# A change to a kernel

A Trainium2 kernel in raw Bass. Each change is traced through the code before it is run; then its result is given, and at the end why.

## The kernel

This version passes the check below. Parts that the changes do not touch are left out, as marked.

~~~python
from contextlib import ExitStack
from math import log, pi
import numpy as np
import concourse.bass as bass
from concourse import mybir
LAYERS = (0, 1, 2, 3, 4, 5, 6, 7)
F32 = mybir.dt.float32
BF16 = mybir.dt.bfloat16
F16 = mybir.dt.float16
I32 = mybir.dt.int32
ALU = mybir.AluOpType
ACT = mybir.ActivationFunctionType
AXX = mybir.AxisListType.X
P = 128
B, S, D = 4, 1024, 128
NT = B * S // P
GROUP = 4
GT = GROUP * P
# ... lines 19 to 23 left out
        self.eng, self.sem, self.n = eng, sem, 0
    def do(self, ins):
        ins.then_inc(self.sem, 1)
        self.n += 1
    def sync(self):
        self.eng.wait_ge(self.sem, self.n)
    def step(self, ins):
        self.do(ins)
        self.sync()
    def restart(self):
        if self.n:
            self.sync()
            self.eng.sem_clear(self.sem)
        self.n = 0
class Core:
    def __init__(self, nc, ctx, dram):
        self.nc, self.ctx, self.dram = nc, ctx, dram
# ... lines 41 to 44 left out
        self.XT = self.sb("XT", [P, B * S])
        self.ident = self.sb("ident", [P, P])
        self.ident16 = self.sb("ident16", [P, P], BF16)
        self.mhalf = self.sb("mhalf", [P, P])
        self.ones_row = self.sb("ones_row", [1, P])
        self.psum = ctx.enter_context(nc.psum_tensor("psum", [P, 8, 512], F32))
# ... lines 51 to 56 left out
    def sb(self, name, shape, dt=F32, ctx=None):
        return (ctx or self.ctx).enter_context(self.nc.sbuf_tensor(name, shape, dt))
    def sem(self, name):
        if self.layer_sems is None:
            return self.ctx.enter_context(self.nc.semaphore(name))
        self.layer_sems.append(self.sem_ctx.enter_context(self.nc.semaphore(name)))
        return self.layer_sems[-1]
# ... lines 64 to 76 left out
def layer_norm(k, tag, twice=False, affine=None, affine_in=None, place=None):
# ... lines 78 to 86 left out
    ctx = k.layer_ctx
# ... lines 88 to 96 left out
    halves = [slice(h * NT // 2, (h + 1) * NT // 2) for h in range(2)]
# ... lines 98 to 100 left out
        for at in halves:
# ... lines 102 to 143 left out
    def scalar(a):
# ... lines 145 to 155 left out
        for g in range(NG):
# ... lines 157 to 160 left out
            dst = k.XT[:, g * GT:(g + 1) * GT]
# ... lines 162 to 173 left out
    k.add(vector=vector, tensor=tensor, scalar=scalar, gpsimd=gpsimd)
# ... lines 175 to 182 left out
    last = count // 2 - 1
# ... lines 184 to 186 left out
def sine_ffn(k):
    nc, d, ctx = k.nc, k.dram, k.layer_ctx
# ... lines 189 to 193 left out
    b2 = k.sb("sf_b2", [1, GT], ctx=ctx)
# ... lines 195 to 200 left out
    w_in, own, pre, presin, coef_in = (k.sem(f"sf_{n}") for n in ("w_in", "own", "pre", "presin", "coef_in"))
# ... lines 202 to 217 left out
        body(0, 0, 0, first=True)
# ... lines 219 to 257 left out
        def body(n, i, g, first=False):
# ... lines 259 to 280 left out
    def scalar(a):
# ... lines 282 to 288 left out
        def take_sine(n, g, f):
            a.wait_ge(frac[f], n + 1)
            a.wait_ge(gated[f], n + 1)
            nc.scalar.activation(sn[f][:, :], r[f][:, :], ACT.Sin, scale=6.283185).then_inc(sine[f], 1)
# ... lines 293 to 295 left out
        def body(n, i, g, first=False):
# ... lines 297 to 327 left out
    k.add(sync=sync, vector=vector, scalar=scalar, tensor=tensor)
def delta_net(k):
    nc, d, ctx = k.nc, k.dram, k.layer_ctx
    H = d["L0_attn_Wb"].shape[1]
    HD = D // H
    C = P // B
    HC = C // 2
    NCH = S // C
    Q = 4
# ... lines 337 to 352 stand in the diff
        at = arena[:, place[0]:place[0] + size]
# ... lines 354 to 399 stand in the diff
    var_in, root_in, norm_in, aff_in, om_in, back_in, x_in = map(sem, ("var_in", "root_in", "norm_in", "aff_in", "om_in", "back_in", "x_in"))
    layer = k.layers
    XTc = k.XT[:, :].rearrange("p (c b t) -> p c b t", c=NCH, b=B)
    xt = layer_norm(k, "dn", place=lambda i, g: XTc[:, g * (NCH // 2):(g + 1) * (NCH // 2), bass.ds(i, 1), :].rearrange("p c o t -> p c (o t)"))
    bank = lambda n: k.psum[:, n, :]
    WS, XB = 4, 7
    def sync(s):
        if layer:
# ... lines 408 to 428 stand in the diff
            s.dma_start(macro(Tt[m % 2]), of_macro(tst, m)).then_inc(t_loaded[m % 2], 16)
# ... lines 430 to 436 stand in the diff
            for b in range(B):
                dst = om[b, m * P:(m + 1) * P, :].rearrange("(q t) e -> t q e", q=Q)
                s.dma_start(dst, O[m % 2][b * C:(b + 1) * C, :, :]).then_inc(om_in, 16)
            s.wait_ge(om_in, B * 16 * (m + 1))
            if m >= 2:
                s.wait_ge(x_in, m - 1)
            s.dma_start(back[m % 2], om[:, m * P:(m + 1) * P, :].rearrange("b p e -> p b e")).then_inc(back_in, 16)
# ... lines 444 to 477 stand in the diff
            if y == 0:
                t.wait_ge(t_loaded[m % 2], 16 * (m // 2 + 1))
                if c:
                    t.wait_ge(wt_out, c)
# ... lines 482 to 488 stand in the diff
        def turn_w(c):
            t.wait_ge(xa_out, c + 1)
            nc.tensor.transpose(k.psum[:, XB, 2 * D:3 * D], X[c % 3][:, 0, :], k.ident[:, :]).then_inc(wt_in, 1)
# ... lines 492 to 499 left out
        def to_state(c, y):
            m, q = c // Q, c % Q
            t.wait_ge(v_in, 2 * c + y + 1)
            if q == 0 and y == 0:
                t.wait_ge(km_in, 2 * (m + 1))
# ... lines 505 to 517 left out
        def present(c, y):
# ... lines 519 to 522 left out
                    t.wait_ge(p_loaded[m % 2], 16 * (m // 2 + 1))
            for h in range(y * HP, (y + 1) * HP):
# ... lines 525 to 531 stand in the diff
        t.wait_ge(w_in, 64)
        for g in range(2):
            t.wait_ge(xt[g], NG // 2 + 1)
        for m in range(M + 2):
# ... lines 536 to 547 stand in the diff
            turn_w(c) if c == 0 else None
        for c in range(NCH):
# ... lines 550 to 559 left out
            if c < NCH - 2:
                solved_part(c + 2, 0)
            to_state(c, 1)
            if c < NCH - 2:
                solved_part(c + 2, 1)
        for y in range(2):
# ... lines 566 to 614 stand in the diff
                a.wait_ge(v_in, 2 * (c - 2))
            nc.scalar.copy(X[c % 3].rearrange("p y (h e) -> p h y e", h=H),
                           k.psum[:, XB, 0:2 * D].rearrange("p (h y e) -> p h y e", h=H, y=2)).then_inc(xa_out, 1)
        def turned(c):
# ... lines 619 to 621 left out
            nc.scalar.copy(Wt[c % 2], k.psum[:, XB, 2 * D:3 * D]).then_inc(wt_out, 1)
        def outputs(m):
# ... lines 624 to 626 left out
            nc.scalar.copy(O[m % 2].rearrange("p q e -> p (q e)"), bank(5 + m % 2)).then_inc(o_out, 1)
        solution(0)
# ... lines 629 to 634 stand in the diff
                outputs(c // Q - 1)
            if c < NCH - 2:
                solution(c + 2)
# ... lines 638 to 694 stand in the diff
        def affine(m):
            o = O[m % 2]
            p.wait_ge(norm_in, m + 1)
            c_.step(nc.gpsimd.tensor_tensor(o, o, lnw[:, :].unsqueeze(1).to_broadcast([P, Q, D]), ALU.mult))
            c_.step(nc.gpsimd.tensor_tensor(o, o, lnb[:, :].unsqueeze(1).to_broadcast([P, Q, D]), ALU.add))
            c_.restart()
            p.sem_inc(aff_in, 1)
        def add(m):
            p.wait_ge(back_in, 16 * (m + 1))
            xs = k.X[:, :, :].rearrange("p (b m) e -> p b m e", b=B)[:, :, m, :]
            nc.gpsimd.tensor_tensor(xs, xs, back[m % 2], ALU.add).then_inc(x_in, 1)
        half_keys(0)
        half_keys(1)
        for m in range(M):
            roots(m)
            affine(m)
            if m < M - 2:
# ... lines 712 to 714 left out
        add(M - 1)
        p.wait_ge(x_in, M)
# ... lines 717 to 759 stand in the diff
                v.wait_ge(xa_out, c + 1)
            nc.vector.tensor_tensor(V[y], X[c % 3][:, 1, :], k.psum[:, WS, 0:D], ALU.subtract).then_inc(v_in, 1)
# ... lines 762 to 767 left out
        def join(c, y):
            if y == 0:
# ... lines 770 to 772 left out
                nc.vector.tensor_scalar(Vs[c % 2], V[0], upper_half[:, 0:1], None, ALU.mult).then_inc(low_v, 1)
# ... lines 774 to 776 left out
            nc.vector.scalar_tensor_tensor(Vs[c % 2], V[1], upper_half[:, 1:2], Vs[c % 2], ALU.mult, ALU.add).then_inc(vs_in, 1)
# ... lines 778 to 790 left out
        def normalise(m):
            z = m % 2
            v.wait_ge(root_in, m + 1)
            for q in range(Q):
                c_.do(nc.vector.tensor_scalar(O[z][:, q, :], O[z][:, q, :], mv[z][:, q, 0:1], root[z][:, q:q + 1], ALU.subtract, ALU.mult))
# ... lines 796 to 813 stand in the diff
                if c >= Q and c % Q == 2 and y == 0:
                    normalise(c // Q - 1)
        measure(M - 1)
        normalise(M - 1)
    k.add(sync=sync, vector=vector, scalar=scalar, tensor=tensor, gpsimd=gpsimd)
def channel_mix(k):
    nc, d, ctx = k.nc, k.dram, k.layer_ctx
# ... lines 821 to 823 left out
    part = [k.sb(f"cm_part{q}", [P, GT], ctx=ctx) for q in range(2)]
# ... lines 825 to 829 left out
    w_in, own, a_own = (k.sem(f"cm_{n}") for n in ("w_in", "own", "a_own"))
    mix_in = [k.sem(f"cm_mix_in{g}") for g in range(2)]
    rk = [k.free_sem(f"cm_rk{g}") for g in range(2)]
    acted = [k.free_sem(f"cm_acted{g}") for g in range(2)]
# ... lines 834 to 837 left out
    def sync(s):
        if layer:
            s.wait_ge(k.layer_done, layer)
        for dst, src in ((wr, "cm_wr"), (wk, "cm_wk"), (wv, "cm_wv"), (mu, "cm_mu")):
            s.dma_start(dst[:, :], d[src]).then_inc(w_in, 16)
# ... lines 843 to 909 left out
    k.add(sync=sync, vector=vector, scalar=scalar, tensor=tensor)
def dense_experts(k):
    nc, d, ctx = k.nc, k.dram, k.layer_ctx
# ... lines 913 to 919 left out
    lg, pr, w = (k.sb(f"de_{n}", [P, NT, E], ctx=ctx) for n in ("lg", "pr", "w"))
# ... lines 921 to 923 left out
    w_in, own, centred, exped, weighed, a_own = (k.sem(f"de_{n}") for n in ("w_in", "own", "centred", "exped", "weighed", "a_own"))
# ... lines 925 to 940 left out
        for dst, src in ((gw, "L1_ffn_gate_w"), (gb, "de_gb"), (ew, "de_ew"), (eb, "L1_ffn_expert_b")):
# ... lines 942 to 1012 left out
    def vector(v):
# ... lines 1014 to 1021 left out
        wide = lambda x: x[:, :].unsqueeze(2).to_broadcast([P, NT, E])
# ... lines 1023 to 1063 left out
    k.add(sync=sync, vector=vector, scalar=scalar, tensor=tensor, gpsimd=gpsimd)
def test_time_mlp(k):
    nc, d, ctx = k.nc, k.dram, k.layer_ctx
# ... lines 1067 to 1069 left out
    T = P // B
    NCH = S // T
    SWEEPS = 3
    R = 3 * P
# ... lines 1074 to 1092 left out
    b1, b2 = ws[:, D:D + 1], ws[:, D + 1:D + 2]
    bank = lambda n: k.psum[:, n, :]
    PREP, HB, PB, YB, QB, DB, TB, WB = range(8)
    w_in = k.sem("tt_w_in")
# ... lines 1097 to 1102 left out
        for dst, src in ((wkv, "L1_attn_W_KV"), (wq, "L1_attn_W_Q"), (w0, "tt_w0"), (earlier, "tt_earlier"), (ones, "tt_ones")):
# ... lines 1104 to 1322 left out
    q_psum, hq, sq, a_q, yq = ([k.sem(f"tt_{n}{g}") for g in range(2)] for n in ("q_psum", "hq", "sq", "a_q", "yq"))
# ... lines 1324 to 1386 left out
    k.add(sync=sync, vector=vector, scalar=scalar, tensor=tensor, gpsimd=gpsimd)
# ... lines 1388 to 1390 left out
    def of(self, per, add=0, by=1):
# ... lines 1392 to 1396 left out
def attention(k, tag, H, HD, blocked):
    nc, d, ctx = k.nc, k.dram, k.layer_ctx
# ... lines 1399 to 1401 left out
    NTB = S // P
# ... lines 1403 to 1420 left out
    parts = {n: [k.sb(f"{tag}_p{n}{g}", [P, 3, GT], BF16, ctx=ctx) for g in range(2)] for n in "qk"}
# ... lines 1422 to 1439 left out
    stk = {n: nc.dram_tensor(f"{tag}_{n}stk", (N, KR, S), BF16, kind="Internal").ap() for n in "qk"}
    bank = lambda n: k.psum[:, n, :]
# ... lines 1442 to 1444 left out
    w_in, ready, own, p_own, v_done = map(mk, ("w_in", "ready", "own", "p_own", "v_done"))
# ... lines 1446 to 1456 left out
    if blocked:
        xt = layer_norm(k, tag)
        n_w = 4
        O = k.XT
# ... lines 1461 to 1466 left out
    def heads(eng, body):
        for c in range(first_heads):
            body(Head(0, c), c)
        with eng.Fori(0, rounds) as i:
            for c in range(first_heads, first_heads + 3):
                body(Head(i, c), None)
        for c in range(N - last_heads, N):
            body(Head(0, c), c)
    def ring(n, at):
        which = 0 if n.c == 0 and at < 10 else -1
        slot = (17 * n.c + at + which) % 3
        back = 17 * n.c + at + which - 3
# ... lines 1479 to 1486 left out
    def sync(s):
# ... lines 1488 to 1500 left out
        with s.Fori(0, B) as i:
            for g in range(2):
                s.wait_ge(split[g], i + 1)
                k.plain(s)
                for n in "qk":
                    for blk, part in enumerate(order[n]):
                        dst = stk[n][bass.ds(i * H, H), blk * HD:(blk + 1) * HD, g * GT:(g + 1) * GT]
# ... lines 1508 to 1511 left out
        def load(n):
            b = n.c % 3
            for t_, dst in (("q", qs), ("k", ks)):
                src = stk[t_][bass.ds(n.of(1), 1), :, :].rearrange("n r s -> (n r) s")
# ... lines 1516 to 1536 left out
    def tensor(t):
# ... lines 1538 to 1567 left out
        def key_scores(n, x_, h):
            b = n.c % 3
            slot, wait = ring(n, 2 * x_ + h + (x_ >= 5))
            if wait:
                t.wait_ge(*wait)
                k.plain(t)
            nc.tensor.matmul(bank(4 + slot), ks[b][K0:P, x_ * P:(x_ + 1) * P], qs[b][K0:P, h * HALF:(h + 1) * HALF],
                             start=True, stop=True).then_inc(st_in[h], 1)
# ... lines 1576 to 1598 left out
        def body(n, c):
            for x_ in range(NTB):
                if x_ == 0:
                    t.wait_ge(m_in[n.c % 3], n.third(48, 49))
                lead = n.at((x_ + LEAD) // NTB)
                r = (x_ + LEAD) % NTB
                ahead = c is None or lead.c < N
# ... lines 1606 to 1614 stand in the diff
                    values(n, (x_ - 3) // 2)
                if x_ == 4 and c != 0:
                    turn_out(n.at(-1), (n, 10))
        for R in range(LEAD):
            n = Head(0, R // NTB)
            if R % NTB == 0:
# ... lines 1621 to 1626 left out
    def scalar(a):
        with a.Fori(0, B) as i:
            for g in range(2):
# ... lines 1630 to 1632 left out
                for z, n in enumerate("qk"):
                    if blocked:
                        nc.scalar.copy(parts[n][g][:, 0, :], bank(3 * g + z)).then_inc(upper_in[g], 1)
                    else:
                        nc.scalar.activation(parts[n][g][:, 0, :], bank(3 * g + z), ACT.Identity, bias=bias[:, z:z + 1]).then_inc(upper_in[g], 1)
                a.wait_ge(rest_in[g], i + 2)
                k.plain(a)
                for n in "qk":
                    nc.scalar.copy(parts[n][g][:, 1, :], rest[n][g][:, :]).then_inc(middle_in[g], 1)
        def take_out(n):
# ... lines 1643 to 1646 left out
            nc.scalar.copy(oT[n.c % 3][:, :], bank(VB)).then_inc(oT_in, 1)
        def body(n, c):
            for x_ in range(NTB):
                for h in range(2):
                    slot, _ = ring(n, 2 * x_ + h + (x_ >= 5))
                    a.wait_ge(st_in[h], n.of(8, x_ + 1))
                    if c != 0 and x_ % 2 == 0 and h == 0:
                        a.wait_ge(pv, n.of(4, x_ // 2 - 3))
                    nc.scalar.activation(pt[2 * x_ + h][:, :], bank(4 + slot), ACT.Exp, scale=SCALE).then_inc(pt_in, 1)
# ... lines 1656 to 1670 left out
        c_ = Chain(p, p_own)
# ... lines 1672 to 1731 left out
    def vector(v):
        c_ = Chain(v, own)
# ... lines 1734 to 1740 left out
        with v.Fori(0, B) as i:
            for g in range(2):
                v.wait_ge(projected[g], i + 1)
                k.plain(v)
                src = bank(3 * g + 2).rearrange("p (m h e) -> p h m e", m=GROUP, h=H)
                dst = vall[:, bass.ds(i * H, H), g * GROUP:(g + 1) * GROUP, 0:HD]
# ... lines 1747 to 1763 left out
        def row_max(n, r):
# ... lines 1765 to 1772 left out
            src = k.psum[:, 2 * slot:2 * slot + 2, :].rearrange("p b s -> p (b s)")
# ... lines 1774 to 1788 left out
        def finish(n, at):
            g = n.c % 3
            slot, _ = ring(*at)
            osum = bank(4 + slot)[:, 0:NTB * V1].rearrange("p (r e) -> p r e", e=V1)
            v.wait_ge(turned, n.of(1, 2))
            if blocked:
# ... lines 1795 to 1798 left out
                dst = O[:, :].rearrange("p (r c) -> p r c", r=NTB)[:, :, bass.ds(n.of(HD), HD)]
            else:
# ... lines 1801 to 1804 left out
                dst = onorm[g][:, :, :]
# ... lines 1806 to 1819 left out
        for R in range(LEAD):
# ... lines 1821 to 1827 left out
    k.add(sync=sync, vector=vector, scalar=scalar, tensor=tensor, gpsimd=gpsimd)
    if blocked:
        project_out(k, tag, O, H, HD, all_done, 1)
def project_out(k, tag, O, H, HD, head_done, N):
    nc, d, ctx = k.nc, k.dram, k.layer_ctx
    NTB = S // P
# ... lines 1834 to 1836 left out
    w_in = k.sem(f"{tag}_ow_in")
# ... lines 1838 to 1887 left out
    k.add(sync=sync, vector=vector, scalar=scalar, tensor=tensor)
def routed_ffn(k):
    nc, d, ctx = k.nc, k.dram, k.layer_ctx
    E, _, HID = d["L3_ffn_w1"].shape
    G, KEEP, K = 4, 2, 2
    PAIR = NT * K
# ... lines 1894 to 1898 left out
    consts = k.sb("rf_consts", [P, G * G + E * E + PAIR + E * K * E + 2 + P], ctx=ctx)
# ... lines 1900 to 1904 left out
    tri4, tri8, pos, delta, half, ones = const(G * G), const(E * E), const(PAIR), const(E * K * E), const(2), const(P)
# ... lines 1906 to 1910 left out
    lg, pr, sc = (k.sb(f"rf_{n}", [P, NT, E], ctx=ctx) for n in ("lg", "pr", "sc"))
# ... lines 1912 to 1939 left out
    w_in, own, p_own, centred, exped, counted, counts, xg_in, table_ps, table_in, routed, zeroed, folded, hs_in, ht_ps, ht_in, last_ps = map(
        one, ("w_in", "own", "p_own", "centred", "exped", "counted", "counts", "xg_in", "table_ps", "table_in", "routed",
              "zeroed", "folded", "hs_in", "ht_ps", "ht_in", "last_ps"))
    staged, hid, sig, u_in, outp = pair("staged"), pair("hid"), pair("sig"), pair("u_in", True), pair("outp", True)
# ... lines 1944 to 1948 left out
    bank = lambda n: k.psum[:, n, :]
# ... lines 1950 to 1952 left out
        for dst, src in ((sw1, "rf_sw1"), (sw2, "rf_sw2"), (sw3, "rf_sw3"), (gw, "rf_gw"), (eb, "rf_eb"), (consts, "rf_consts")):
# ... lines 1954 to 2062 left out
    def vector(v):
# ... lines 2064 to 2086 left out
        wide = lambda x: x.unsqueeze(2).to_broadcast([P, NT, E])
# ... lines 2088 to 2101 left out
        flat = lambda x: x[:, :, :, :].rearrange("p n a b -> p n (a b)")
# ... lines 2103 to 2158 left out
    k.add(sync=sync, vector=vector, scalar=scalar, tensor=tensor, gpsimd=gpsimd)
BUILDERS = {7: routed_ffn, 4: lambda k: attention(k, "sa", 8, 16, False), 6: lambda k: attention(k, "ba", 16, 8, True),
            2: test_time_mlp, 3: dense_experts, 5: channel_mix, 0: delta_net, 1: sine_ffn}
def build(nc, dram, out):
    with ExitStack() as ctx:
        k = Core(nc, ctx, dram)
        stored = k.sem("stored")
        def halves(g):
            g.wait_ge(k.consts_in, 64)
            nc.gpsimd.tensor_copy(k.ident16[:, :], k.ident[:, :]).then_inc(k.ident16_in, 1)
        k.add(gpsimd=halves)
# ... lines 2170 to 2174 left out
        k.add(sync=load)
# ... lines 2176 to 2190 left out
        for n, which in enumerate(LAYERS):
# ... lines 2192 to 2211 left out
        k.add(sync=store)
        block = ctx.enter_context(nc.Block())
        @block.sync
        def _(s):
# ... lines 2216 to 2218 left out
        def _(t):
# ... lines 2220 to 2222 left out
        def _(a):
# ... lines 2224 to 2226 left out
        def _(v):
# ... lines 2228 to 2230 left out
        def _(g):
            for f in k.programs["gpsimd"]:
                f(g)
def lay_out(inputs):
# ... lines 2235 to 2239 left out
    col = lambda n: a[n].reshape(-1, P).T
    a["sf_cols"] = np.ascontiguousarray(np.stack([col("L0_ffn_b1"), col("L0_ffn_quantum_phases"),
                                                  col("L0_ffn_quantum_weights_real"), col("L0_ffn_quantum_weights_imag")], 1))
    a["sf_b2"] = np.tile(a["L0_ffn_b2"], GROUP)[None]
    a["dn_wqkv"] = np.concatenate([a[f"L0_attn_W{n}"] for n in "qkvb"], 1)
    a["dn_lnw"] = np.tile(a["L0_attn_ln_w"], (P, 1))
    a["dn_lnb"] = np.tile(a["L0_attn_ln_b"], (P, 1))
# ... lines 2247 to 2253 stand in the diff
    a["cm_mu"] = np.ascontiguousarray(np.stack([a["L2_ffn_mu_r"], a["L2_ffn_mu_k"]], 1))
    a["de_gb"] = np.tile(a["L1_ffn_gate_b"], GROUP)[None]
# ... lines 2256 to 2258 left out
    step = np.arange(P) % (P // B)
# ... lines 2260 to 2268 left out
    for tag, heads in (("sa", 8), ("ba", 16)):
        wide = D // heads + 1
# ... lines 2271 to 2274 left out
    E, G, K = 8, 4, 2
# ... lines 2276 to 2281 left out
    before = lambda n: np.tile((np.arange(n)[None, :] < np.arange(n)[:, None]).astype(f).reshape(-1), (P, 1))
# ... lines 2283 to 2285 left out
    half = np.stack([np.arange(P) < P // 2, np.arange(P) >= P // 2], 1)
# ... lines 2287 to 2300 left out
~~~

## The check

Each version is built for the chip and then run in the instruction-level simulator with its race detector on. The run must end, and the outputs must be finite and agree with the reference within bounds. A version can fail by a data race, a semaphore race, a deadlock, NaN or inf, wrong values, a read of memory that it has not written, or a refusal by the build. The simulator fills memory that was never written with NaN and refuses most reads of bytes that still belong to an earlier tile.

## Change 1, to the kernel above

~~~diff
--- before.py
+++ after.py
@@ -337,16 +337,20 @@
     M = NCH // Q
     HP = H // 2
     W = H * C
-    BLK = 2 * H
+    NB = M // 2
+    NC8 = NCH // NB
     wqkv = k.sb("dn_wqkv", [P, 3 * D + H], ctx=ctx)
     lnw = k.sb("dn_lnw", [P, D], ctx=ctx)
     lnb = k.sb("dn_lnb", [P, D], ctx=ctx)
-    consts = k.sb("dn_consts", [P, 2 * C + D + 4], ctx=ctx)
-    causal, own_heads = consts[:, 0:2 * C], consts[:, 2 * C:2 * C + D]
-    parity, upper_half = consts[:, 2 * C + D:2 * C + D + 2], consts[:, 2 * C + D + 2:2 * C + D + 4]
+    consts = k.sb("dn_consts", [P, C + D + 6], ctx=ctx)
+    causal, own_heads = consts[:, 0:C], consts[:, C:C + D]
+    parity, upper_half, upper_lane = (consts[:, C + D + 2 * j:C + D + 2 * j + 2] for j in range(3))
     R = k.sb("dn_R", [P, NCH, 2, D], ctx=ctx)
     QK = k.sb("dn_QK", [P, NCH, B, 2, C], ctx=ctx)
-    arena = k.sb("dn_arena", [P, C * W + 2 * BLK * HC * HC + BLK * (HC - 1) * (HC - 1)], ctx=ctx)
+    unit = k.XT[:, :].rearrange("p (c e) -> p c e", c=NCH)
+    SPACE = 2 * (2 * 2 * D + Q * D + 2 * Q * P + Q * W + Q * W // 2) + HC * HP * C + HP * (HC - 1) ** 2 + 2 * HP * HC * HC + \
+        2 * (2 * Q * W + 2 * Q * D + D + B * D + 2 * D) + 3 * 2 * D
+    arena = k.sb("dn_arena", [P, SPACE], ctx=ctx)
     place = [0]
     def take(*shape):
         size = int(np.prod(shape))
@@ -354,46 +358,47 @@
         place[0] += size
         names = "abcde"[:len(shape)]
         return at.rearrange(f"p ({' '.join(names)}) -> p {' '.join(names)}", **{n: s for n, s in zip(names, shape)}) if len(shape) > 1 else at
-    lanes = take(C, H, C)
-    L, Tl = take(BLK, HC, HC), take(BLK, HC, HC)
-    prod = take(BLK * (HC - 1) * (HC - 1))
-    place[0] = C * W
     sq, sig = [take(2, D) for _ in range(2)], [take(2, D) for _ in range(2)]
-    vs = take(2, D)
-    kpar = [take(Q, P) for _ in range(2)]
-    Pst, KKst = [take(Q, H, C) for _ in range(2)], [take(Q, H, C) for _ in range(2)]
-    place[0] = C * W
+    kraw = [take(Q, D) for _ in range(2)]
+    kpar = [take(Q, B, 2, C) for _ in range(2)]
+    place[0] = 0
+    back, O = [take(B, D) for _ in range(2)], [take(Q, D) for _ in range(2)]
+    place[0] = 2 * (2 * 2 * D + Q * D + 2 * Q * P)
+    Pst, KKst = [take(Q * B // 2, HP, C) for _ in range(2)], [take(Q * B // 2, HP, HC) for _ in range(2)]
+    L, Tl = take(HC, HP, HC), take(HC, HP, HC)
+    T32 = take(HC, HP, C)
+    prod = take(HP * (HC - 1) ** 2)
     Tt, Pm = [take(Q, H, C) for _ in range(2)], [take(Q, H, C) for _ in range(2)]
     Km = [[take(Q, D) for _ in range(2)] for _ in range(2)]
     X = [take(2, D) for _ in range(3)]
     Wt = [take(P) for _ in range(2)]
     state = [take(B, D) for _ in range(2)]
     V, Vs = [take(D) for _ in range(2)], [take(D) for _ in range(2)]
-    O, back = [take(Q, D) for _ in range(2)], [take(B, D) for _ in range(2)]
-    beta = [k.sb(f"dn_beta{z}", [P, 2 * H], ctx=ctx) for z in range(2)]
-    ss = [k.sb(f"dn_ss{z}", [P, 2 * H], ctx=ctx) for z in range(2)]
-    kscale = k.sb("dn_kscale", [P, 2 * H], ctx=ctx)
-    vscale = k.sb("dn_vscale", [P, 2 * H], ctx=ctx)
-    half = k.sb("dn_half", [P, 2 * H], ctx=ctx)
+    assert place[0] <= SPACE, (place[0], SPACE)
+    beta = [k.sb(f"dn_beta{z}", [P, Q, H], ctx=ctx) for z in range(2)]
+    ss = [k.sb(f"dn_ss{z}", [P, Q, H], ctx=ctx) for z in range(2)]
     stats = k.sb("dn_stats2", [P, Q, 6], ctx=ctx)
     mv = [k.sb(f"dn_mv2{z}", [P, Q, 2], ctx=ctx) for z in range(2)]
     var = k.sb("dn_var", [P, Q], ctx=ctx)
     root = [k.sb(f"dn_root2{z}", [P, Q], ctx=ctx) for z in range(2)]
     om = nc.dram_tensor("dn_om", (B, S, D), F32, kind="Internal").ap()
-    kst = nc.dram_tensor("dn_kst", (NCH, P, W), F32, kind="Internal").ap()
-    pst = nc.dram_tensor("dn_pst", (NCH, P, W), F32, kind="Internal").ap()
-    tst = nc.dram_tensor("dn_tst", (NCH, P, W), F32, kind="Internal").ap()
-    by_lane = lambda x: x.rearrange("c (b j) e -> (c b) (j e)", b=B)
-    of_macro = lambda x, m: x[m * Q:(m + 1) * Q, :, :].rearrange("q p e -> p q e")
+    kst = nc.dram_tensor("dn_kst", (NB, 2, NC8, B, C, HP * HC), F32, kind="Internal").ap()
+    pst = nc.dram_tensor("dn_pst", (NCH, B, C, 2, HP * C), F32, kind="Internal").ap()
+    tst = nc.dram_tensor("dn_tst", (NCH, B, C, 2, HP * C), F32, kind="Internal").ap()
+    of_macro = lambda x, m: x[m * Q:(m + 1) * Q].rearrange("q b t z e -> (b t) q (z e)")
     macro = lambda x: x.rearrange("p q h t -> p q (h t)")
+    head = lambda h: h % 2 * HP + h // 2
     sem = lambda n: k.sem(f"dn_{n}")
     w_in, own, p_own = map(sem, ("w_in", "own", "p_own"))
-    tok_in, tok_free, acted, ss_in, scale_in, r_in = map(sem, ("tok_in", "tok_free", "acted", "ss_in", "scale_in", "r_in"))
-    qt_in, qt_out, kt_in, kt_out = map(sem, ("qt_in", "qt_out", "kt_in", "kt_out"))
-    kpar_in, gram_in, kk_in, p_in = map(sem, ("kpar_in", "gram_in", "kk_in", "p_in"))
-    k_stored, p_stored, lanes_in = map(sem, ("k_stored", "p_stored", "lanes_in"))
-    l_in, clear_in, t_in, tx_in = map(sem, ("l_in", "clear_in", "t_in", "tx_in"))
-    t_stored = [sem(f"t_stored{m}") for m in range(M)]
+    tok_in, vs_done, acted, ss_in, pow_in = map(sem, ("tok_in", "vs_done", "acted", "ss_in", "pow_in"))
+    unit_in, bk_in, bv_in = map(sem, ("unit_in", "bk_in", "bv_in"))
+    qt_in, qt_out, kt_in, kt_out, kb_turned, kb_out = map(sem, ("qt_in", "qt_out", "kt_in", "kt_out", "kb_turned", "kb_out"))
+    gram_in, kk_low, kk_in, p_in = map(sem, ("gram_in", "kk_low", "kk_in", "p_in"))
+    k_stored, p_stored = ([sem(f"{n}_stored{z}") for z in range(2)] for n in "kp")
+    stores = lambda m: 64 * (m // 2 + 1)
+    lanes_in = sem("lanes_in")
+    clear_in, t_in, tx_in = map(sem, ("clear_in", "t_in", "tx_in"))
+    t_stored = [sem(f"t_stored{g}") for g in range(NB)]
     t_loaded, p_loaded = [sem(f"t_loaded{z}") for z in range(2)], [sem(f"p_loaded{z}") for z in range(2)]
     km_in, xa_in, xa_out, wt_in, wt_out, qs_done, pv_done = map(sem, ("km_in", "xa_in", "xa_out", "wt_in", "wt_out", "qs_done", "pv_done"))
     ws_in, v_in, s_in, state_in, low_v, vs_in, o_out = map(sem, ("ws_in", "v_in", "s_in", "state_in", "low_v", "vs_in", "o_out"))
@@ -408,21 +413,34 @@
             s.wait_ge(k.layer_done, layer)
         for dst, src in ((wqkv, "dn_wqkv"), (lnw, "dn_lnw"), (lnb, "dn_lnb"), (consts, "dn_consts")):
             s.dma_start(dst[:, :], d[src]).then_inc(w_in, 16)
+        def store_t(g):
+            s.wait_ge(tx_in, 2 * (g + 1))
+            for z in range(2):
+                dst = tst[g * NC8:(g + 1) * NC8, :, :, z, :].rearrange("c b (y t) e -> (c b y) t e", y=2)
+                s.dma_start(dst, T32[z * (P // 2):(z + 1) * (P // 2), :, :, :].rearrange("p t h s -> p t (h s)")).then_inc(t_stored[g], 16)
         for m in range(M):
-            s.wait_ge(kk_in, 2 * (m + 1))
-            s.dma_start(of_macro(kst, m), macro(KKst[m % 2])).then_inc(k_stored, 16)
-            s.wait_ge(p_in, 4 * (m + 1))
-            s.dma_start(of_macro(pst, m), macro(Pst[m % 2])).then_inc(p_stored, 16)
-            s.wait_ge(k_stored, 16 * (m + 1))
-            some = slice(m * Q * B, (m + 1) * Q * B)
-            s.dma_start(lanes[some, :, :, :].rearrange("p j h t -> p (j h t)"), by_lane(kst)[some, :]).then_inc(lanes_in, 16)
-            s.wait_ge(p_stored, 16 * (m + 1))
-        s.wait_ge(tx_in, 2)
-        for m in range(M):
-            some = slice(m * Q * B, (m + 1) * Q * B)
-            s.dma_start(by_lane(tst)[some, :], lanes[some, :, :, :].rearrange("p j h t -> p (j h t)")).then_inc(t_stored[m], 16)
+            g, at = m // 2, slice(m % 2 * Q, (m % 2 + 1) * Q)
+            rows = [(b2, z, slice(b2 * P // 2 + z * C, b2 * P // 2 + (z + 1) * C)) for b2 in range(2) for z in range(2)]
+            s.wait_ge(kk_in, 4 * (m + 1))
+            for b2, z, part in rows:
+                dst = kst[g, z, at, b2::2, :, :].rearrange("q a t e -> t q a e")
+                s.dma_start(dst, KKst[m % 2][part, :, :, :].rearrange("p (q a) h t -> p q a (h t)", q=Q)).then_inc(k_stored[m % 2], 16)
+            s.wait_ge(p_in, 2 * (m + 1))
+            for b2, z, part in rows:
+                dst = pst[m * Q:(m + 1) * Q, b2::2, :, z, :].rearrange("q a t e -> t q a e")
+                s.dma_start(dst, Pst[m % 2][part, :, :, :].rearrange("p (q a) h t -> p q a (h t)", q=Q)).then_inc(p_stored[m % 2], 16)
+            if m % 2:
+                for z in range(2):
+                    s.wait_ge(k_stored[z], stores(m - 1 + z))
+                if g:
+                    s.wait_ge(t_in, g)
+                s.dma_start(L.rearrange("p t h s -> p (t h s)"), kst[g].rearrange("z c b (y t) e -> (z c b y) (t e)", y=2)).then_inc(lanes_in, 16)
+            elif m >= 4:
+                store_t(m // 2 - 2)
+        for z in range(2):
+            s.wait_ge(p_stored[z], stores(M - 2 + z))
         def load(m):
-            s.wait_ge(t_stored[m], 16)
+            s.wait_ge(t_stored[m // 2], 32)
             if m >= 2:
                 s.wait_ge(xa_out, Q * (m - 1))
                 s.wait_ge(pv_done, Q * (m - 1))
@@ -430,7 +448,10 @@
             s.dma_start(macro(Pm[m % 2]), of_macro(pst, m)).then_inc(p_loaded[m % 2], 16)
         load(0)
         load(1)
+        store_t(NB - 2)
         for m in range(M):
+            if m == M - 4:
+                store_t(NB - 1)
             if m < M - 2:
                 load(m + 2)
             s.wait_ge(aff_in, m + 1)
@@ -444,34 +465,47 @@
     def tensor(t):
         def token_products(u):
             if u:
-                t.wait_ge(tok_free, u)
+                t.wait_ge(vs_done, u)
+                t.wait_ge(acted, 4 * u)
             for q in range(2):
                 last = nc.tensor.matmul(k.psum[:, q, 0:2 * D + H], k.XT[:, (2 * u + q) * P:(2 * u + q + 1) * P], wqkv[:, D:3 * D + H],
                                         start=True, stop=True)
             last.then_inc(tok_in, 1)
         def queries(m):
-            if m:
+            if m >= 2:
+                t.wait_ge(kb_out, m - 1)
+            elif m:
                 t.wait_ge(qt_out, m)
             nc.tensor.matmul(bank(2), wqkv[:, 0:D], k.XT[:, m * GT:(m + 1) * GT], start=True, stop=True).then_inc(qt_in, 1)
         def turn_keys(m):
-            t.wait_ge(r_in, 4 * (m + 1))
+            t.wait_ge(unit_in, m + 1)
             if m:
-                t.wait_ge(kt_out, m)
+                t.wait_ge(kt_out, 2 * m)
             for q in range(Q):
-                last = nc.tensor.transpose(k.psum[:, 3, q * P:(q + 1) * P], R[:, Q * m + q, 0, :], k.ident[:, :])
+                last = nc.tensor.transpose(k.psum[:, 3, q * P:(q + 1) * P], unit[:, Q * m + q, :], k.ident[:, :])
             last.then_inc(kt_in, 1)
+            t.wait_ge(bk_in, m + 1)
+            t.wait_ge(qt_out, min(m + 2, M))
+            if m == M - 1:
+                t.wait_ge(kb_out, m)
+            for q in range(Q):
+                last = nc.tensor.transpose(k.psum[:, 2, q * P:(q + 1) * P], R[:, Q * m + q, 0, :], k.ident[:, :])
+            last.then_inc(kb_turned, 1)
         def gram(m):
-            t.wait_ge(kpar_in, 2 * (m + 1))
+            t.wait_ge(kt_out, 2 * (m + 1))
+            t.wait_ge(kb_out, m + 1)
+            t.wait_ge(qt_out, m + 1)
             if m:
-                t.wait_ge(p_in, 4 * m)
+                t.wait_ge(p_in, 2 * m)
+                t.wait_ge(kk_in, 4 * m)
             for q in range(Q):
-                for z in range(2):
+                for b in range(B):
                     for hp in range(HP):
                         rows = slice(hp * C, (hp + 1) * C)
-                        for b in range(B):
-                            out = k.psum[b * C:(b + 1) * C, 4 + hp, :].rearrange("p (y x) -> p y x", y=2)
-                            last = nc.tensor.matmul(out[:, :, (2 * q + z) * C:(2 * q + z + 1) * C], kpar[z][rows, q, b * C:(b + 1) * C],
-                                                    QK[rows, Q * m + q, b, :, :], start=True, stop=True)
+                        col = (q * B // 2 + b // 2) * 2 * C
+                        last = nc.tensor.matmul(k.psum[b % 2 * (P // 2):(b % 2 + 1) * (P // 2), 4 + hp, col:col + 2 * C],
+                                                kpar[m % 2][rows, q, b, :, :].rearrange("p z t -> p (z t)"),
+                                                QK[rows, Q * m + q, b, :, :].rearrange("p y t -> p (y t)"), start=True, stop=True)
             last.then_inc(gram_in, 1)
         def solved_part(c, y):
             m, q = c // Q, c % Q
@@ -482,7 +516,7 @@
             for h in range(y * HP, (y + 1) * HP):
                 for b in range(B):
                     at = slice(b * C, (b + 1) * C)
-                    last = nc.tensor.matmul(k.psum[at, XB, 2 * h * HD:2 * (h + 1) * HD], Tt[m % 2][at, q, h, :],
+                    last = nc.tensor.matmul(k.psum[at, XB, 2 * h * HD:2 * (h + 1) * HD], Tt[m % 2][at, q, head(h), :],
                                             R[at, c, :, h * HD:(h + 1) * HD], start=True, stop=True)
             if y:
                 last.then_inc(xa_in, 1)
@@ -525,7 +559,7 @@
                 for b in range(B):
                     at = slice(b * C, (b + 1) * C)
                     col = q * D + h * HD
-                    last = nc.tensor.matmul(k.psum[at, 5 + m % 2, col:col + HD], Pm[m % 2][at, q, h, :], Vs[c % 2][at, h * HD:(h + 1) * HD],
+                    last = nc.tensor.matmul(k.psum[at, 5 + m % 2, col:col + HD], Pm[m % 2][at, q, head(h), :], Vs[c % 2][at, h * HD:(h + 1) * HD],
                                             start=False, stop=True, skip_group_check=True)
             if y:
                 last.then_inc(pv_done, 1)
@@ -536,12 +570,15 @@
             if m < M:
                 token_products(2 * m)
                 queries(m)
+            if m >= 2:
+                gram(m - 2)
+            if m < M:
                 token_products(2 * m + 1)
             if 1 <= m <= M:
                 turn_keys(m - 1)
-            if m >= 2:
-                gram(m - 2)
-        t.wait_ge(p_in, 4 * M)
+        t.wait_ge(p_in, 2 * M)
+        t.wait_ge(kk_in, 4 * M)
+        t.wait_ge(bv_in, M)
         for c in range(2):
             for y in range(2):
                 solved_part(c, y)
@@ -566,49 +603,59 @@
             present(NCH - 1, y)
     def scalar(a):
         def act(u):
-            z = u % 2
+            z, m, two = u % 2, u // 2, slice(u % 2 * 2, u % 2 * 2 + 2)
             a.wait_ge(tok_in, u + 1)
             if u >= 2:
-                a.wait_ge(r_in, 2 * (u - 1))
+                a.wait_ge(vs_done, u - 1)
+                a.wait_ge(ss_in, u - 1)
+            if m >= 2:
+                a.wait_ge(bk_in, m - 1)
+                a.wait_ge(bv_in, m - 1)
             nc.scalar.activation(sq[z], k.psum[:, 0:2, 0:D], ACT.Square).then_inc(acted, 1)
-            nc.scalar.activation(beta[z][:, :].rearrange("p (q h) -> p q h", q=2), k.psum[:, 0:2, 2 * D:2 * D + H], ACT.Sigmoid).then_inc(acted, 1)
             nc.scalar.activation(sig[z], k.psum[:, 0:2, D:2 * D], ACT.Sigmoid).then_inc(acted, 1)
+            nc.scalar.activation(beta[m % 2][:, two, :], k.psum[:, 0:2, 2 * D:2 * D + H], ACT.Sigmoid).then_inc(acted, 1)
+            nc.scalar.copy(kraw[m % 2][:, two, :], k.psum[:, 0:2, 0:D]).then_inc(acted, 1)
         def queries(m):
             a.wait_ge(qt_in, m + 1)
             nc.scalar.copy(QK[:, Q * m:Q * (m + 1), :, 0, :].rearrange("p q b t -> p (q b) t"),
                            bank(2).rearrange("p (a t) -> p a t", t=C)).then_inc(qt_out, 1)
         def keys(m):
             a.wait_ge(kt_in, m + 1)
+            if m >= 2:
+                a.wait_ge(gram_in, m - 1)
+            for z in range(2):
+                nc.scalar.activation(kpar[m % 2][:, :, :, z, :].rearrange("p q b t -> p (q b) t"),
+                                     bank(3).rearrange("p (a t) -> p a t", t=C), ACT.Copy, scale=parity[:, z:z + 1]).then_inc(kt_out, 1)
+            a.wait_ge(kb_turned, m + 1)
             nc.scalar.copy(QK[:, Q * m:Q * (m + 1), :, 1, :].rearrange("p q b t -> p (q b) t"),
-                           bank(3).rearrange("p (a t) -> p a t", t=C)).then_inc(kt_out, 1)
-        def gram_out(m):
+                           bank(2).rearrange("p (a t) -> p a t", t=C)).then_inc(kb_out, 1)
+        def gram_low(m):
             a.wait_ge(gram_in, m + 1)
             if m >= 2:
-                a.wait_ge(k_stored, 16 * (m - 1))
+                a.wait_ge(k_stored[m % 2], stores(m - 2))
             for y in range(2):
-                src = k.psum[:, 4 + 2 * y:6 + 2 * y, 2 * P:4 * P].rearrange("p g (q x) -> p g q x", q=Q)
-                dst = KKst[m % 2][:, :, y * HP:(y + 1) * HP, :].rearrange("p q (g z) t -> p g q (z t)", g=2)
-                nc.scalar.copy(dst, src).then_inc(kk_in, 1)
+                src = k.psum[:, 4 + 2 * y:6 + 2 * y, :].rearrange("p g (a e x) -> p g a e x", e=2, x=C)[:, :, :, 1, 0:HC]
+                dst = KKst[m % 2][:, :, 2 * y:2 * y + 2, :].rearrange("p a g t -> p g a t")
+                nc.scalar.activation(dst, src, ACT.Copy, scale=upper_half[:, 0:1]).then_inc(kk_low, 1)
+        def widen(g):
+            a.wait_ge(t_in, g + 1)
+            if g:
+                a.wait_ge(t_stored[g - 1], 32)
+            for y in range(2):
+                nc.scalar.activation(T32[:, :, :, y * HC:(y + 1) * HC], Tl, ACT.Copy, scale=upper_lane[:, y:y + 1]).then_inc(tx_in, 1)
+        a.wait_ge(w_in, 64)
         for m in range(M + 2):
+            if m >= 6 and m % 2 == 0:
+                widen(m // 2 - 3)
             if m < M:
                 act(2 * m)
                 queries(m)
+            if m >= 2:
+                gram_low(m - 2)
+            if m < M:
                 act(2 * m + 1)
             if 1 <= m <= M:
                 keys(m - 1)
-            if m >= 2:
-                gram_out(m - 2)
-        a.wait_ge(lanes_in, 16 * M)
-        a.wait_ge(k_stored, 16 * M)
-        a.wait_ge(p_stored, 16 * M)
-        halves = lambda x: x.rearrange("p (y j) h (z t) -> p y j h z t", y=2, z=2)
-        blocks = lambda x: x.rearrange("p (y h) j t -> p y h j t", y=2)
-        for y in range(2):
-            nc.scalar.copy(blocks(L)[:, y, :, :, :], halves(lanes)[:, y, :, :, y, :].rearrange("p j h t -> p h j t")).then_inc(l_in, 1)
-        a.wait_ge(t_in, 1)
-        a.wait_ge(clear_in, 2)
-        for y in range(2):
-            nc.scalar.copy(halves(lanes)[:, y, :, :, y, :].rearrange("p j h t -> p h j t"), blocks(Tl)[:, y, :, :, :]).then_inc(tx_in, 1)
         def solution(c):
             a.wait_ge(xa_in, c + 1)
             if c >= 3:
@@ -629,6 +676,10 @@
         turned(0)
         solution(1)
         for c in range(NCH):
+            if c == 1:
+                widen(NB - 2)
+            if c == HC + 4:
+                widen(NB - 1)
             if c < NCH - 1:
                 turned(c + 1)
             if c and c % Q == 0:
@@ -638,57 +689,30 @@
         outputs(M - 1)
     def gpsimd(p):
         c_ = Chain(p, p_own)
-        c_.step(nc.gpsimd.memset(half[:, :], 0.5))
-        c_.restart()
-        p.wait_ge(w_in, 64)
-        def scales(u):
-            z = u % 2
-            p.wait_ge(ss_in, u + 1)
-            if u:
-                p.wait_ge(r_in, 2 * u)
-            c_.do(nc.gpsimd.tensor_scalar(ss[z][:, :], ss[z][:, :], 1e-24, None, ALU.max))
-            c_.step(nc.gpsimd.tensor_scalar(beta[z][:, :], beta[z][:, :], 1e-37, None, ALU.max))
-            c_.do(nc.gpsimd.tensor_tensor(ss[z][:, :], ss[z][:, :], k.mhalf[:, 0:2 * H], ALU.pow))
-            c_.step(nc.gpsimd.tensor_tensor(vscale[:, :], beta[z][:, :], half[:, :], ALU.pow))
-            c_.step(nc.gpsimd.tensor_tensor(kscale[:, :], ss[z][:, :], vscale[:, :], ALU.mult))
-            c_.restart()
-            p.sem_inc(scale_in, 1)
-        def halves(m):
-            p.wait_ge(kt_out, m + 1)
-            if m:
-                p.wait_ge(gram_in, m)
-            for z in range(2):
-                src = QK[:, Q * m:Q * (m + 1), :, 1, :].rearrange("p q b t -> p (q b) t")
-                nc.gpsimd.tensor_scalar(kpar[z].rearrange("p q (b t) -> p (q b) t", b=B), src, parity[:, z:z + 1], None,
-                                        ALU.mult).then_inc(kpar_in, 1)
-        for m in range(M + 1):
-            if m < M:
-                scales(2 * m)
-            if m >= 1:
-                halves(m - 1)
-            if m < M:
-                scales(2 * m + 1)
-        p.wait_ge(k_stored, 16 * M)
-        p.wait_ge(p_stored, 16 * M)
-        p.wait_ge(gram_in, M)
-        flat = Tl.rearrange("p b j t -> p b (j t)")
+        flat = Tl.rearrange("p j h t -> p (j h t)")
         c_.step(nc.gpsimd.memset(flat, 0.0))
-        c_.step(nc.gpsimd.memset(flat[:, :, 0:HC * HC:HC + 1], 1.0))
+        for h in range(HP):
+            c_.do(nc.gpsimd.memset(flat[:, h * HC:h * HC + (HC - 1) * (HP * HC + 1) + 1:HP * HC + 1], 1.0))
         c_.restart()
         p.sem_inc(clear_in, 1)
-        p.wait_ge(l_in, 2)
-        c_.step(nc.gpsimd.memset(lanes.rearrange("p j h t -> p (j h t)"), 0.0))
-        c_.restart()
-        p.sem_inc(clear_in, 1)
-        p.wait_ge(tx_in, 2)
         c_.step(nc.gpsimd.memset(state[0], 0.0))
         c_.restart()
         p.sem_inc(state_in, 1)
+        def powers(m):
+            p.wait_ge(ss_in, 2 * (m + 1))
+            c_.step(nc.gpsimd.tensor_scalar(ss[m % 2][:, :, :], ss[m % 2][:, :, :], 1e-24, None, ALU.max))
+            c_.restart()
+            nc.gpsimd.tensor_tensor(ss[m % 2][:, :, :].rearrange("p q h -> p (q h)"), ss[m % 2][:, :, :].rearrange("p q h -> p (q h)"),
+                                    k.mhalf[:, 0:Q * H], ALU.pow).then_inc(pow_in, 1)
+        p.wait_ge(w_in, 64)
+        for m in range(M):
+            powers(m)
         def half_keys(m):
+            p.wait_ge(unit_in, m + 1)
             if m >= 2:
                 p.wait_ge(s_in, 2 * Q * (m - 1))
             for y in range(2):
-                nc.gpsimd.tensor_scalar(Km[m % 2][y], R[:, m * Q:(m + 1) * Q, 0, :], upper_half[:, y:y + 1], None, ALU.mult).then_inc(km_in, 1)
+                nc.gpsimd.tensor_scalar(Km[m % 2][y], unit[:, m * Q:(m + 1) * Q, :], upper_half[:, y:y + 1], None, ALU.mult).then_inc(km_in, 1)
         def roots(m):
             p.wait_ge(var_in, m + 1)
             nc.gpsimd.tensor_tensor(root[m % 2][:, :], var[:, :], k.mhalf[:, 0:Q], ALU.pow).then_inc(root_in, 1)
@@ -717,43 +741,57 @@
         p.sem_inc(k.layer_done, 1)
     def vector(v):
         c_ = Chain(v, own)
-        def scales(u):
-            z = u % 2
-            v.wait_ge(acted, 3 * (u + 1))
-            if u >= 2:
-                v.wait_ge(scale_in, u - 1)
-            nc.vector.tensor_reduce(ss[z][:, :], sq[z].rearrange("p q (h e) -> p (q h) e", h=H), AXX, ALU.add).then_inc(ss_in, 1)
-            if u:
-                v.wait_ge(r_in, 2 * u)
-            c_.step(nc.vector.tensor_tensor(vs, k.psum[:, 0:2, D:2 * D], sig[z], ALU.mult))
-            c_.restart()
-            v.wait_ge(scale_in, u + 1)
-            heads = lambda x: x.rearrange("p q (h e) -> p q h e", h=H)
-            wide = lambda x: x[:, :].rearrange("p (q h) -> p q h", q=2).unsqueeze(3).to_broadcast([P, 2, H, HD])
-            nc.vector.tensor_tensor(heads(R[:, 2 * u:2 * (u + 1), 0, :]), heads(k.psum[:, 0:2, 0:D]), wide(kscale), ALU.mult).then_inc(r_in, 1)
-            v.wait_ge(r_in, 2 * u + 1)
-            v.sem_inc(tok_free, 1)
-            nc.vector.tensor_tensor(heads(R[:, 2 * u:2 * (u + 1), 1, :]), heads(vs), wide(vscale), ALU.mult).then_inc(r_in, 1)
+        def sums(u):
+            z, m, two = u % 2, u // 2, slice(u % 2 * 2, u % 2 * 2 + 2)
+            v.wait_ge(acted, 4 * u + 1)
+            nc.vector.tensor_reduce(ss[m % 2][:, two, :], sq[z].rearrange("p q (h e) -> p q h e", h=H), AXX, ALU.add).then_inc(ss_in, 1)
+            v.wait_ge(acted, 4 * (u + 1))
+            nc.vector.tensor_tensor(R[:, 2 * u:2 * (u + 1), 1, :], k.psum[:, 0:2, D:2 * D], sig[z], ALU.mult).then_inc(vs_done, 1)
+        heads = lambda x: x.rearrange("p q (h e) -> p q h e", h=H)
+        wide = lambda x: x[:, :, :].unsqueeze(3).to_broadcast([P, Q, H, HD])
+        def scales(m):
+            at = slice(m * Q, (m + 1) * Q)
+            v.wait_ge(acted, 8 * (m + 1))
+            v.wait_ge(vs_done, 2 * (m + 1))
+            nc.vector.tensor_tensor(heads(R[:, at, 1, :]), heads(R[:, at, 1, :]), wide(beta[m % 2]), ALU.mult).then_inc(bv_in, 1)
+            v.wait_ge(pow_in, m + 1)
+            v.wait_ge(qt_in, m + 1)
+            nc.vector.tensor_tensor(heads(unit[:, at, :]), heads(kraw[m % 2]), wide(ss[m % 2]), ALU.mult).then_inc(unit_in, 1)
+            v.wait_ge(unit_in, m + 1)
+            nc.vector.tensor_tensor(heads(R[:, at, 0, :]), heads(unit[:, at, :]), wide(beta[m % 2]), ALU.mult).then_inc(bk_in, 1)
         def gram_out(m):
             if m >= 2:
-                v.wait_ge(p_stored, 16 * (m - 1))
+                v.wait_ge(p_stored[m % 2], stores(m - 2))
             for y in range(2):
-                v.wait_ge(kk_in, 2 * m + y + 1)
+                v.wait_ge(kk_low, 2 * m + y + 1)
+                src = k.psum[:, 4 + 2 * y:6 + 2 * y, :].rearrange("p g (a e x) -> p g a e x", e=2, x=C)
                 for g in range(2):
-                    src = k.psum[:, 4 + 2 * y + g, 0:2 * P].rearrange("p (q x) -> p q x", q=Q)
-                    h = (2 * y + g) * 2
-                    nc.vector.tensor_tensor(Pst[m % 2][:, :, h:h + 2, :].rearrange("p q z t -> p q (z t)"), src,
-                                            causal.unsqueeze(1).to_broadcast([P, Q, 2 * C]), ALU.mult).then_inc(p_in, 1)
-        def inverse():
-            v.wait_ge(l_in, 2)
-            v.wait_ge(clear_in, 1)
-            v.wait_ge(p_stored, 16 * M)
-            for r in range(1, HC):
-                pr = prod[:, 0:BLK * r * r].rearrange("p (b j i) -> p b j i", b=BLK, j=r)
-                c_.step(nc.vector.tensor_tensor(pr, Tl[:, :, 0:r, 0:r], L[:, :, r, 0:r].unsqueeze(2).to_broadcast([P, BLK, r, r]), ALU.mult))
-                c_.step(nc.vector.tensor_reduce(Tl[:, :, 0:r, r], pr, AXX, ALU.add, negate=True))
+                    dst = KKst[m % 2][:, :, 2 * y + g, :]
+                    nc.vector.scalar_tensor_tensor(dst, src[:, g, :, 1, HC:C], upper_half[:, 1:2], dst, ALU.mult, ALU.add).then_inc(kk_in, 1)
+                dst = Pst[m % 2][:, :, 2 * y:2 * y + 2, :].rearrange("p a g t -> p g a t")
+                nc.vector.tensor_tensor(dst, src[:, :, :, 0, :], causal.unsqueeze(1).unsqueeze(1).to_broadcast([P, 2, Q * B // 2, C]),
+                                        ALU.mult).then_inc(p_in, 1)
+        over_heads = lambda x: x.rearrange("p j h t -> p h j t")
+        def solve(g, first, last):
+            if first == 1:
+                v.wait_ge(lanes_in, 16 * (g + 1))
+                if g:
+                    v.wait_ge(tx_in, 2 * g)
+                else:
+                    v.wait_ge(clear_in, 1)
+            for r in range(first, last + 1):
+                multiply(r)
+                add_up(r)
             c_.restart()
-            v.sem_inc(t_in, 1)
+            if last == HC - 1:
+                v.sem_inc(t_in, 1)
+        def multiply(r):
+            pr = prod[:, 0:HP * r * r].rearrange("p (h j i) -> p h j i", h=HP, j=r)
+            row = L[:, 0:r, :, r].rearrange("p i h -> p h i").unsqueeze(2).to_broadcast([P, HP, r, r])
+            c_.step(nc.vector.tensor_tensor(pr, over_heads(Tl)[:, :, 0:r, 0:r], row, ALU.mult))
+        def add_up(r):
+            pr = prod[:, 0:HP * r * r].rearrange("p (h j i) -> p h j i", h=HP, j=r)
+            c_.step(nc.vector.tensor_reduce(over_heads(Tl)[:, :, 0:r, r], pr, AXX, ALU.add, negate=True))
         def values(c, y):
             v.wait_ge(ws_in, 2 * c + y + 1)
             if y == 0:
@@ -796,18 +834,36 @@
             c_.restart()
             v.sem_inc(norm_in, 1)
         v.wait_ge(w_in, 64)
+        pieces = ((1, 9), (10, 12), (13, 14), (15, 15))
         for m in range(M + 2):
+            g = m // 2 - 2
             if m < M:
-                scales(2 * m)
-                scales(2 * m + 1)
+                sums(2 * m)
+            if g >= 0:
+                solve(g, *pieces[2 * (m % 2)])
             if m >= 2:
                 gram_out(m - 2)
-        inverse()
-        v.wait_ge(tx_in, 2)
+            if 1 <= m <= M:
+                scales(m - 1)
+            if m < M:
+                sums(2 * m + 1)
+            if g >= 0:
+                solve(g, *pieces[2 * (m % 2) + 1])
         for c in range(NCH):
+            r = c - 3
+            if r == 1:
+                v.wait_ge(lanes_in, 16 * NB)
+                v.wait_ge(tx_in, 2 * (NB - 1))
             for y in range(2):
                 values(c, y)
                 join(c, y)
+                if y == 0 and 0 < r < HC:
+                    multiply(r)
+                if y == 1 and 0 < r < HC:
+                    add_up(r)
+                    if r == HC - 1:
+                        c_.restart()
+                        v.sem_inc(t_in, 1)
                 keep(c, y)
                 if c >= Q and c % Q == 1 and y == 0:
                     measure(c // Q - 1)
@@ -1606,9 +1662,9 @@
                 if ahead and r == 0:
                     t.wait_ge(loaded[lead.c % 3], lead.third(32 * len(copies), 32 * len(copies)))
                 for h in range(2):
-                    key_scores(n, x_, h)
                     if ahead:
                         rows_scores(lead, r, h)
+                    key_scores(n, x_, h)
                 if x_ == 1 and c != 0:
                     values(n.at(-1), 3)
                 if x_ in (3, 5, 7):
@@ -2247,7 +2303,7 @@
     C, HD = P // B, D // a["L0_attn_Wb"].shape[1]
     r, x = (np.arange(P) % C)[:, None], np.arange(C)[None, :]
     p, col, two = np.arange(P)[:, None], np.arange(P)[None, :], np.arange(2)[None, :]
-    parts = [x >= r, x >= r, p // HD == col // HD, p // HD % 2 == two, p % C // (C // 2) == two]
+    parts = [x >= r, p // HD == col // HD, p // HD % 2 == two, p % C // (C // 2) == two, p % 2 == two]
     a["dn_consts"] = np.concatenate([np.asarray(m, f) for m in parts], 1)
     for n in ("r", "k", "v"):
         a[f"cm_w{n}"] = np.ascontiguousarray(a[f"L2_ffn_W_{n}"].T)
~~~

### Trace

**1. Inventory.**
- Sizes: `causal` shrinks, `upper_lane` is added, `unit` becomes a view of `k.XT`, and the arena is relaid.
- DRAM `kst`, `pst`, `tst` are reshaped and semaphores renamed (`unit_in`, `bk_in`, `bv_in`, `kk_low`, `pow_in`, `kb_*`; `k_stored` and `p_stored` in pairs).
- Sync: four row stores per macro, lane loads per group, `store_t`.
- Tensor: beta-key transposes in bank 2, gram in banks 4 to 7, `head(h)`.
- Scalar: `kraw`, parity keys, `gram_low`, `widen`. GpSimd: `Tl` clear, `powers`, `half_keys` from `unit`. Vector: `sums`, `scales`, `solve` in pieces, the last group inside the chunk loop.
- Attention: `rows_scores` moves before `key_scores`. `lay_out`: new constants.

**2. Sizes.** C=32 and HC=16. `parity` and the 32-row pairs give HD=16, H=8, HP=4. W=256, NCH=32, M=8, NB=4, NC8=8. First arena part: 1024+1024+2048=4096 words, equal to the reset `place[0]`. Then 3072 for `Pst`/`KKst`, 2048 for `L`/`Tl`, 2048 for `T32`, 900 for `prod`, 4096 for `Tt`/`Pm`, 2048 for `Km`, 768, 256, 1024 and 512. The sum is 20868, exactly SPACE. The old arena was 19984, so growth is about 3.5 KB. The full SBUF total cannot be formed from the printed lines. The constants are 32+128+2+2+2=166 columns, equal to C+D+6.

**3. Does writing `unit` destroy XT columns still needed?** `scales(m)` writes columns 512m to 512m+511. Their readers are `token_products(2m)`, `token_products(2m+1)` and `queries(m)`. The writer waits `vs_done` 2(m+1), which follows both token products through `acted` and `tok_in`, and `qt_in` m+1. For m=0 these are 2 and 1; for m=7, 16 and 8. All readers are finished.

**4. Banks 0 to 3.** `token_products(u)` waits `vs_done` u and `acted` 4u, covering the vector read and all four scalar reads. Bank 2 alternates: `queries(1)` waits `qt_out` 1; `turn_keys(0)` waits `qt_out` 2; `queries(2)` waits `kb_out` 1; `turn_keys(7)` waits `qt_out` 8 and `kb_out` 7. Each names the latest reader. Bank 3 waits `kt_out` 2m, matching two increments per macro.

**5. Scalar and vector buffers.** `act(u)` rewrites `sq` after `ss_in` u-1 and `sig` after `vs_done` u-1, the uses of u-2. `beta` and `kraw` wait `bk_in` and `bv_in` m-1; `bk_in` follows `unit_in`, the `kraw` reader. `ss[m%2]` is rewritten after `scales(m-2)`, which waited `pow_in` and `unit_in`. `kpar[m%2]` waits `gram_in` m-1. Same-engine reads have waits: `vs_done` before the in-place beta multiply, `unit_in` before the `bk` multiply. The Trainium skill's VectorE page says DRAIN alone would not suffice, and these waits supply it.

**6. Gram and its readers.** One matmul has K=32 at row 32hp and M=64 at output partition 0 or 64, columns (2q+b//2)·64 onward in bank 4+hp. Different row tiles use different banks, so the PSUM page's row-tile collision does not arise. `gram(m)` waits `p_in` 2m and `kk_in` 4m; `kk_in` follows `kk_low`, so scalar reads are covered too. Scalar takes banks 4,5 then 6,7; vector starts each pair after `kk_low` 2m+y+1, so they never share a bank. Each VectorE instruction has one PSUM tensor input.

**7. Stores and DRAM indices.** KKst partition is b2·64+z·32+t, slot (q,a), b=2a+b2; the destination `b2::2` agrees. `kst[g]` as (z c b y) gives 2·8·4·2=128 partitions of 16·64=1024 words, matching `L`. Four DMAs give 64 per use, and `stores(m-2)` is reached before the buffer is rewritten, so the next four cannot mix in.

**8. Is the asymmetric L read the right way round?** Gram is now k_i·(beta_j k_j), so orientation matters. `L[:, 0:r, :, r]` takes rows i<r and column r: beta_r k_r·k_i, which is A[r,i]. `Tl[j,r]` = −Σ Tl[j,i]A[r,i] is the transposed inverse, as lhsT needs. Entries below the diagonal stay zero and the diagonal one: step 65 from 16h ends at 16h+975, inside 1024. Later groups overwrite each column r before reading it. `widen` masks by p%2, the fastest lane index y. `tst` holds (z, hp) heads, and `head(h)` is h%2·4+h//2. R holds beta k and beta v, and `Km` holds unit keys, so the recurrence is consistent.

**9. Group schedule, as a deadlock question.**
- Group 0: the lane load at sync m=1 needs `kk_in` 8, given in vector iteration 3; `solve(0)` runs in iterations 4 and 5; `widen(0)` at scalar m=6; `store_t(0)` at sync m=4, which itself needs iteration 6. It proceeds.
- `solve(1)` waits `tx_in` 2, already queued at the top of scalar iteration 6, before `act(12)`.
- `widen(1)` at scalar m=8 waits `t_stored[0]` 32, given by sync m=4. The group 3 load waits `t_in` 3, at the end of vector iteration 9, guarding `L`.
- After `load(0)`, `load(1)`, sync blocks in `store_t(2)` until `widen(2)` at scalar c=1; chunks 0 to 2 need only macro 0.

**10. The last group.** Vector starts r=1 at c=4 after `lanes_in` 64 and `tx_in` 6; r=15 ends at c=18 with `t_in` 4. `widen(3)` at scalar c=20 needs chunks up to 21, in macro 5, which sync loads at m=3. Sync m=4 then runs `store_t(3)` before `load(6)`; chunk 24 is first needed by tensor at c=22. No cycle.

**11. Overlays and phase change.** `O` and `back` lie over `sq`, `sig`, `kraw`. Tensor waits `p_in` 16, `kk_in` 32 and `bv_in` 8 before chunk work, and vector reaches `gram_out(7)` after `scales(7)`, so the old reads precede any `O` write. Scalar waits `w_in` 64 before using `parity`. `T32` waits `t_stored[g-1]`.

**12. Chains and Pool.** `multiply` and `add_up` use `step`, so every result is waited before its reader; `restart` in `measure` and `normalise` clears only a drained count. Pool's dependent `max` and `pow` are separated by `step` and `restart`.

**13. Attention swap.** The load wait for `rows_scores` stands before the `h` loop, and `key_scores` writes 4+slot while the row maxima read `2*slot`. The body of `rows_scores` and part of the vector loop are left out, so its waits cannot be closed; nothing printed makes a row score depend on the key score of the same step.

**14. Weighing.** No fault is found. The riskiest access is `unit` written over XT, closed by `v.wait_ge(qt_in, m + 1)` with `vs_done`. Residual doubt lies in the unseen attention waits (a hang) and the unformed SBUF total. The forecast is a pass.

Verdict before the run: it passes the check (chance of passing: 82 in 100).

### Result

The version passed the check. It also gave the right result on a Trainium2 chip.

## Why change 1 passed

A near version failed with a semaphore race:

~~~text
SemaphoreRace: Activation (I-9289) waits for semaphore $132 dn_k_stored >= 64, which can be met by SP (I-80) (incremented it to 16), SP (I-81) (incremented it to 32), SP (I-82) (incremented it to 48), SP (I-83) (incremented it to 64) and also by SP (I-90) (incremented it to 80), SP (I-91) (incremented it to 96), SP (I-92) (incremented it to 112), SP (I-93) (incremented it to 128): on hardware the wait may pass after either.
~~~

From that version to this one (the hunks that bear on the fault; 3 others are left out):

~~~diff
--- before.py
+++ after.py
@@ -395,5 +395,7 @@
     qt_in, qt_out, kt_in, kt_out, kb_turned, kb_out = map(sem, ("qt_in", "qt_out", "kt_in", "kt_out", "kb_turned", "kb_out"))
     gram_in, kk_low, kk_in, p_in = map(sem, ("gram_in", "kk_low", "kk_in", "p_in"))
-    k_stored, p_stored, lanes_in = map(sem, ("k_stored", "p_stored", "lanes_in"))
+    k_stored, p_stored = ([sem(f"{n}_stored{z}") for z in range(2)] for n in "kp")
+    stores = lambda m: 64 * (m // 2 + 1)
+    lanes_in = sem("lanes_in")
     clear_in, t_in, tx_in = map(sem, ("clear_in", "t_in", "tx_in"))
     t_stored = [sem(f"t_stored{g}") for g in range(NB)]
@@ -423,11 +425,12 @@
             for b2, z, part in rows:
                 dst = kst[g, z, at, b2::2, :, :].rearrange("q a t e -> t q a e")
-                s.dma_start(dst, KKst[m % 2][part, :, :, :].rearrange("p (q a) h t -> p q a (h t)", q=Q)).then_inc(k_stored, 16)
+                s.dma_start(dst, KKst[m % 2][part, :, :, :].rearrange("p (q a) h t -> p q a (h t)", q=Q)).then_inc(k_stored[m % 2], 16)
             s.wait_ge(p_in, 2 * (m + 1))
             for b2, z, part in rows:
                 dst = pst[m * Q:(m + 1) * Q, b2::2, :, z, :].rearrange("q a t e -> t q a e")
-                s.dma_start(dst, Pst[m % 2][part, :, :, :].rearrange("p (q a) h t -> p q a (h t)", q=Q)).then_inc(p_stored, 16)
+                s.dma_start(dst, Pst[m % 2][part, :, :, :].rearrange("p (q a) h t -> p q a (h t)", q=Q)).then_inc(p_stored[m % 2], 16)
             if m % 2:
-                s.wait_ge(k_stored, 64 * (m + 1))
+                for z in range(2):
+                    s.wait_ge(k_stored[z], stores(m - 1 + z))
                 if g:
                     s.wait_ge(t_in, g)
@@ -629,5 +633,5 @@
             a.wait_ge(gram_in, m + 1)
             if m >= 2:
-                a.wait_ge(k_stored, 64 * (m - 1))
+                a.wait_ge(k_stored[m % 2], stores(m - 2))
             for y in range(2):
                 src = k.psum[:, 4 + 2 * y:6 + 2 * y, :].rearrange("p g (a e x) -> p g a e x", e=2, x=C)[:, :, :, 1, 0:HC]
@@ -758,5 +762,5 @@
         def gram_out(m):
             if m >= 2:
-                v.wait_ge(p_stored, 64 * (m - 1))
+                v.wait_ge(p_stored[m % 2], stores(m - 2))
             for y in range(2):
                 v.wait_ge(kk_low, 2 * m + y + 1)
~~~

The change is easiest to break where each macro's four stores to `kst` are counted. Sync issues macro 1's stores after `kk_in` 8 and waits for `k_stored` only under `if m % 2`, after issuing them. Two macros' stores can therefore be in flight together.

The near version put both on one semaphore. Its `gram_low(2)` waited `64 * (m - 1)` = 64, the message's value. I-80 to I-83 raise the count to 64 and I-90 to I-93 to 128: likely macros 0 and 1, four `kst` stores each. The message says either set can meet the wait. The DMA page agrees: increments of two DMAs in flight on one semaphore can fill the count before the earlier data has landed. `KKst[0]` could then be rewritten while still being read.

Here `.then_inc(k_stored[m % 2], 16)` separates them, and `gram_low(2)` waits `k_stored[0]` for `stores(0)` = 64. Macro 2's stores, the next on that semaphore, need `kk_in` 12, which follows `gram_low(2)`'s own `kk_low`. So no other increment can meet the wait. `gram_out` waits `p_stored[m % 2]` likewise; a race on the old `p_stored` wait is not run.

The rule is from the message and the DMA page.

The trace in hindsight. Step 7 decided it: `stores(m-2)` guards reuse and "the next four cannot mix in". It leaves out that the other macro's four are what the split by parity keeps apart, and step 14 names `unit` over XT as riskiest instead.

A false step: step 1, "four row stores per macro"; `rows` has four entries used for `kst` and again for `pst`, so eight, four per semaphore.

Step 13, and step 12 on `measure`, rest on left-out lines. The pass settles the doubts about a hang in attention and the unformed SBUF total.

To carry over. When a change splits one buffer's store into several DMAs, or no longer waits for one buffer's store before it issues the next (the kernel before change 1 waited `k_stored` in every macro), check for each wait whether DMAs of the neighbouring buffer that it does not count can increment the same semaphore, ordered neither after the wait nor after the increments it counted. If so, give each buffer its own semaphore and recount the threshold.
